# A change to a kernel

A Trainium2 kernel in raw Bass. Each change is traced through the code before it is run; then its result is given, and at the end why.

## The inputs

From the reference program:

~~~python
kernel_name = 'mk_vit_tower_d2_tok_img768_r4_90d567'
~~~

The reference program's inputs, by name, type and shape:

~~~text
x: float32 [64, 3, 224, 224]
L0_tok_W: float32 [192, 768]
L0_tok_b: float32 [192]
L0_tok_class_token: float32 [1, 192]
L0_tok_pos_embed: float32 [197, 192]
L0_attn_proj_w: float32 [192, 192]
L0_attn_proj_b: float32 [192]
L0_ffn_w_fc: float32 [768, 192]
L0_ffn_b_fc: float32 [768]
L0_ffn_w_proj: float32 [192, 768]
L0_ffn_b_proj: float32 [192]
L0_ffn_alpha_e: float32 [3]
L0_ffn_alpha_r: float32 [3]
L1_attn_W_qkv: float32 [192, 2304]
L1_attn_W_0: float32 [768, 192]
L1_ffn_w1: float32 [768, 192]
L1_ffn_b1: float32 [768]
L1_ffn_alpha_w1: float32 [768]
L1_ffn_alpha_a1: float32 [192]
L1_ffn_w2: float32 [192, 768]
L1_ffn_b2: float32 [192]
L1_ffn_alpha_w2: float32 [192]
L1_ffn_alpha_a2: float32 [768]
~~~

## The kernel

This version passes the check below. Parts that the changes do not touch are left out, as marked.

~~~python
from contextlib import ExitStack
import numpy as np
import concourse.bass as bass
from concourse import mybir
F32 = mybir.dt.float32
F16 = mybir.dt.float16
BF16 = mybir.dt.bfloat16
I32 = mybir.dt.int32
ALU = mybir.AluOpType
ACT = mybir.ActivationFunctionType
AX = mybir.AxisListType
P = 128
D = 192
KH = 96
LO = D - P
PATCH_K = 6
SEQ = 197
TAIL = SEQ - P
ROWS = (P, TAIL)
COLS = (slice(0, P), slice(P, SEQ))
HID = 768
HC = HID // P
HEADS = 12
DH = 64
PAIRS = HEADS // 2
NQ = 64
NK = SEQ - NQ
# ... lines 28 to 32 left out
QK_SCALE = 0.25
PARTS = ((0, 0), (0, 1), (1, 0))
FIRST = P - TAIL
REST = TAIL - FIRST
LEFT_PAIRS = P // REST
EMBED_CHOICES = (96, 144, 192)
RATIO_CHOICES = (2, 3, 4)
def build(nc, A, out):
    n_img = A["x"].shape[0]
    with ExitStack() as ctx:
        def sb(name, shape, dt=F32):
            return ctx.enter_context(nc.sbuf_tensor(name, shape, dt))
        S = {
            "h": sb("h", [P, n_img, 2, D]),
            "stats": sb("stats", [P, n_img * 2, 6]),
            "mean": sb("mean", [P, n_img * 2]),
            "moments": sb("moments", [P, n_img * 2, 2]),
            "shift": sb("shift", [P, n_img * 2]),
            "growth": sb("growth", [P, n_img * 2]),
            "rstd": sb("rstd", [P, n_img * 2]),
            "ident": sb("ident", [P, P]),
# ... lines 54 to 56 left out
            "pb": sb("pb", [P, D]),
            "fc": sb("fc", [P, 2, 2, HID], F16),
            "fc_bias": sb("fc_bias", [P, HC]),
            "fp": sb("fp", [P, 2, HC, D], F16),
            "fp_bias": sb("fp_bias", [P, D]),
            "wqkv": sb("wqkv", [P, 2, 2, 3 * HID], F16),
            "wo": sb("wo", [P, 2, HC, D], F16),
            "q1": sb("q1", [KH, 2, HID], BF16),
            "q2": sb("q2", [P, HC, D], F16),
# ... lines 66 to 81 left out
def left_tiles(n_img):
    pairs = n_img // 2
# ... lines 84 to 86 left out
def left_hidden(h):
    return h[:].rearrange("p i c d -> p (i c d)").bitcast(F16).rearrange("p (i s) -> p i s", s=4 * D)[:, :, 2 * D:2 * D + 2 * PAIRS * REST]
def stacked_products(w, x):
    high, both, low = (x[:, k] for k in range(3))
    return [(w[:, 0, 0], high), (w[:, 0, 0], low), (w[:, 1, 0], high), (w[:, 0, 1], both), (w[:, 1, 1], both)]
# ... lines 92 to 102 stand in the diff
    def ps(name, shape, dt=F32):
        return ctx.enter_context(nc.psum_tensor(name, shape, dt))
    def sem(name):
        return ctx.enter_context(nc.semaphore(name))
    return sb, ps, sem
def ahead(s):
    return s.count("'") - s.count("^")
def later(value):
    return not (isinstance(value, int) and value <= 0)
def rounds(eng, order, count, step, after=None, first=1):
    after = after or {}
    shifts = [ahead(s) for s in order]
# ... lines 115 to 134 left out
def embed_attend(nc, A, S, n_img):
    h, RAW_FROM, RAW_SIZE = S["h"], 50, 13 * 2 * D
    count = n_img // 2
    SP = SEQ + 1
# ... lines 139 to 141 left out
    PE_ORDER = ("E1 t^^^^ x^^^ j^^^^^ m^^^^ E0' s^^^").split()
    ACT_ORDER = ("h1 n^^^ k^^^^ x^^^ h0' e^^^^ g^^^^^").split()
    DVE_ORDER = ("b1^ r^ i^^^^^ s^^^^^^^ f^^^^^^ m^^^^ x^^^ a0 p^^^^ b0 o^^^^^ t^^^^ a1").split()
    POOL_ORDER = ("l00 l01 l02 l10 l11 q1^ q2^ q3^ q4^ q5^ l12 q6^ q7^ q8^ q9^ q10^ "
                 "q11^ q12^ q13^ q14^ q15^").split()
    with ExitStack() as ctx:
        sb, ps, sem = stage_tools(nc, ctx)
# ... lines 149 to 153 left out
        used = [0]
# ... lines 155 to 175 left out
        EDGES = sorted({r * e for r in RATIO_CHOICES for e in EMBED_CHOICES})
        SPANS = [slice(lo, hi) for lo, hi in zip([0] + EDGES, EDGES)]
        part = raw(P, 3, len(EDGES))
# ... lines 179 to 182 left out
        m1, m2 = S["mean_a1"], S["mean_a2"]
# ... lines 184 to 191 left out
        xn = [sb(f"xn{b}", [P, 2, 2, D]) for b in range(2)]
        xs = [sb(f"xs{b}", [P, 2, 2, 2, D], F16) for b in range(2)]
        xt = [sb(f"xt{b}", [KH, 2, 2, 2, SP], F16) for b in range(2)]
        pr = [sb(f"pr{b}", [P, NK]) for b in range(2)]
        prs = [sb(f"prs{b}", [P, 2, NK], F16) for b in range(2)]
        pt = [sb(f"pt{b}", [P, 2, 2 * P], F16) for b in range(2)]
        o = [sb(f"o{b}", [P, 3, 2, NQ], F16) for b in range(2)]
        two_of = lambda name, *shape: [sb(f"{name}{b}", [P, *shape]) for b in range(2)]
        mx, nmx, rsum, rinv = two_of("mx", 1), two_of("nmx", 1), two_of("rsum", 1), two_of("rinv", 1)
        st = two_of("st", 4, 6)
        mv = sb("mv", [P, 2, 4, 2])
        var, halved, negated, t2, y, rstd, my, zero, eps, minus_half, three_halves, unit = (
# ... lines 204 to 306 left out
                def copy(dst, src):
                    return nc.scalar.activation(dst, src, ACT.Copy)
# ... lines 309 to 382 left out
                def work(n):
                    keep_working(t, n, spare, tok_w[:, 0, 0, 0:P], tok_w[:, 0, 0:2, :])
# ... lines 385 to 521 left out
                            last = v.scalar_tensor_tensor(out=S["fc"][:, 1, k, span], in0=r_fc[:, k, span], scalar=coef[:, k, n:n + 1],
                                                          in1=S["fc"][:, 0, k, span], op0=ALU.mult, op1=ALU.subtract)
# ... lines 524 to 527 left out
                    then(v.tensor_tensor(S["fp"][:, 1], r_fp[:], S["fp"][:, 0], ALU.subtract))
# ... lines 529 to 611 left out
                then(v.tensor_copy(pb_high[:], S["pb"][:]))
                then(v.tensor_tensor(pb_rest[:], S["pb"][:], pb_high[:], ALU.subtract))
                then(v.tensor_scalar(pb_row[:], pb_high[:], S["ident"][:, 0:1], None, ALU.mult))
                v.scalar_tensor_tensor(out=pb_two[:], in0=pb_rest[:], scalar=S["ident"][:, 1:2], in1=pb_row[:], op0=ALU.mult, op1=ALU.add)\
# ... lines 616 to 621 left out
def norm_tables(nc, sb, sem, S, tag, keys=False):
    n = S["mean"].shape[1]
    tmp = [sb(f"{tag}_tmp{k}", [P, n])[:] for k in range(3)] if keys else [S["shift"][:], S["growth"][:], S["moments"][:, :, 0]]
    step, root_ready = sem(f"{tag}_step"), sem(f"{tag}_root_ready")
# ... lines 626 to 628 left out
    half = D / 2
# ... lines 630 to 662 left out
    pairs = 2 * turns
# ... lines 664 to 668 left out
    end = turns - (1 + deepest) // 2
# ... lines 670 to 678 left out
def mlp_0(nc, A, S, n_img):
    h, hl, mean, rstd = S["h"], left_tokens(S), S["mean"], S["rstd"]
    count = n_img // 2
    PAIR = 2 * SEQ
    QKV_PART = 3 * HID // 2
    PE_ORDER = "U T' D^".split()
    ACT_ORDER = "g0 g1 h0 g2 h1 g3 h2 g4 h3 g5 h4 h5 c' u''".split()
    DVE_ORDER = "n' w0 w1 w2 w3 w4 w5 x' f^".split()
    with ExitStack() as ctx:
        sb, ps, sem = stage_tools(nc, ctx)
        xn = [sb(f"m_xn{b}", [P, 2, 2, 2 * P]) for b in range(2)]
        xt = [sb(f"m_xt{b}", [P, 3, PAIR], F16) for b in range(2)]
# ... lines 691 to 701 left out
        m1, m2 = S["mean_a1"], S["mean_a2"]
# ... lines 703 to 705 left out
        (keys_added, xn_made, turned, xt_hi, xt_split, fc_made, gelu_made, hid_hi, hid_split, made_y, bias_added, h_done) = map(sem, (
            "m_keys_added", "m_xn_made", "m_turned", "m_xt_hi", "m_xt_split", "m_fc_made", "m_gelu_made", "m_hid_hi", "m_hid_split", "m_made_y",
            "m_bias_added", "m_h_done"))
        (quantised_loaded, qkv_loaded, wo_loaded, step, keys_scaled, weights_hi, quantised_done, qkv_done) = map(sem, (
            "m_quantised_loaded", "m_qkv_loaded", "m_wo_loaded", "m_step", "m_keys_scaled", "m_weights_hi", "m_quantised_done", "m_qkv_done"))
        norm_v, norm_s = norm_tables(nc, sb, sem, S, "n1", keys=True)
        quantised_loads = [(r_w1, A["w1"]), (a_w1, A["alpha_w1_rows"]), (a_w1c, A["alpha_w1_cols"]), (r_w2, A["w2"]), (a_w2, A["alpha_w2"])]
        with nc.Block() as block:
            @block.sync
            def _(sp):
                for dst, src in quantised_loads:
                    sp.dma_start(dst, src).then_inc(quantised_loaded, 16)
                for p in range(count):
                    if p == 16:
                        sp.wait_ge(quantised_done, 1)
                        for k in range(2):
                            sp.dma_start(r_qkv[:, k], A["wqkv"][:, k]).then_inc(qkv_loaded, 16)
                    if p == 22:
                        sp.wait_ge(qkv_done, 1)
                        sp.dma_start(r_wo, A["wo"]).then_inc(wo_loaded, 16)
                    m, row = divmod(p, LEFT_PAIRS)
                    sp.wait_ge(h_done, p + 1)
                    sp.dma_start(h[TAIL:P, 2 * p, 1, :], h[0:FIRST, 2 * p + 1, 1, :]).then_inc(S["moved"], 16)
                    sp.dma_start(hl[row * REST:(row + 1) * REST, m, :], h[FIRST:TAIL, 2 * p + 1, 1, :]).then_inc(S["moved"], 16)
            @block.vector
            def _(dve):
                v = nc.vector
                done = [0]
                def then(ins):
                    done[0] += 1
                    ins.then_inc(step, 1)
                    dve.wait_ge(step, done[0])
# ... lines 738 to 746 left out
                def invert_rows(n):
                    part = slice(n * HID // 4, (n + 1) * HID // 4)
# ... lines 749 to 765 left out
                b, rows, picked = S["q2_bias"], S["bias_rows"], S["picked"]
# ... lines 767 to 784 left out
                    then(v.tensor_tensor(S["wo"][:, 1], r_wo[:], S["wo"][:, 0], ALU.subtract))
                def low_qkv(n):
                    k, part = n // 2, slice((n % 2) * QKV_PART, (n % 2 + 1) * QKV_PART)
# ... lines 788 to 793 left out
                def job(s, p, like):
                    b, kind = like % 2, s[0]
                    if kind == "n":
                        dve.wait_ge(keys_added, p + 1)
                        if later(p - 1):
# ... lines 799 to 805 stand in the diff
                        v.tensor_tensor(xt[b][:, 2, :], bank_x[0][:, 0:PAIR], xt[b][:, 0, :], ALU.subtract)
                        v.tensor_tensor(xt[b][LO:P, 1, :], bank_x[1][LO:P, 0:PAIR], xt[b][LO:P, 1, :], ALU.subtract).then_inc(xt_split, 1)
                    elif kind == "w":
                        f = int(s[1])
                        dve.wait_ge(hid_hi, HC * p + f + 1)
                        v.tensor_tensor(hid[b][:, 1, f, :], act_out[(2 * b + f) % 4][:], hid[b][:, 0, f, :], ALU.subtract).then_inc(hid_split, 1)
# ... lines 812 to 840 left out
            def _(act):
                def copy(dst, src):
                    return nc.scalar.activation(dst, src, ACT.Copy)
                def scale_keys(k):
                    keys = r_qkv[:, :, 0:2 * HID].rearrange("p k (n g t) -> p k n g t", g=2, t=P)
                    def make():
                        act.wait_ge(qkv_loaded, 32)
                        nc.scalar.activation(keys[:, k, :, 1], keys[:, k, :, 1], ACT.Copy, scale=KEY_SCALE).then_inc(keys_scaled, 1)
                    return make
                def high_qkv(n):
                    k, part = n // 2, slice((n % 2) * QKV_PART, (n % 2 + 1) * QKV_PART)
                    def make():
                        act.wait_ge(keys_scaled, k + 1)
                        copy(S["wqkv"][:, 0, k, part], r_qkv[:, k, part]).then_inc(weights_hi, 1)
                    return make
                def high_wo():
                    act.wait_ge(wo_loaded, 16)
                    copy(S["wo"][:, 0], r_wo).then_inc(weights_hi, 1)
                def job(s, p, like):
# ... lines 860 to 866 left out
                    elif kind == "c":
                        act.wait_ge(turned, p + 1)
# ... lines 869 to 878 left out
                    else:
                        f = int(s[1])
                        act.wait_ge(gelu_made, HC * p + f + 1)
                        copy(hid[b][:, 0, f, :], act_out[(2 * b + f) % 4][:]).then_inc(hid_hi, 1)
# ... lines 883 to 885 left out
            def _(pe):
                t = nc.tensor
                def work(n, r):
                    keep_working(t, n, bank_h[r][:, 0:PAIR], S["fc"][:, 0, 0, 0:P], S["fc"][:, 0, 0, 0:PAIR])
                def job(s, p, like):
                    b = like % 2
                    if s == "T":
# ... lines 893 to 902 left out
                        last.then_inc(turned, 1)
# ... lines 904 to 915 left out
                    else:
# ... lines 917 to 919 left out
                        for m in range(2):
                            for c in range(2):
                                lo = m * SEQ + c * P
                                for f in range(HC):
                                    for j, (pa, pb) in enumerate(PARTS):
                                        last = t.matmul(bank_y[m][0:ROWS[c], c * D:(c + 1) * D], hid[b][:, pa, f, lo:lo + ROWS[c]],
                                                        S["fp"][:, pb, f, :], start=(f == 0 and j == 0), stop=(f == HC - 1 and j == 2))
                        last.then_inc(made_y, 1)
                rounds(pe, PE_ORDER, count, job, first=2)
                work(13, 0)
def attention_1(nc, S, n_img):
# ... lines 931 to 944 stand in the diff
        return s.count("'") - s.count("^")
# ... lines 946 to 952 stand in the diff
            while at >= 0:
                if 0 <= i - back + ahead(JOBS[at]) < n_img:
                    return JOBS[at], ahead(JOBS[at]) - back - ahead(s)
                at -= 2
            at += len(JOBS)
        return None
    def later(value):
# ... lines 960 to 995 stand in the diff
        norm_v, norm_s = norm_tables(nc, sb, sem, S, "n2")
        def own(odd):
# ... lines 998 to 1006 stand in the diff
        def left(s, img):
            return {"x": (xt_split, img + 1), "q": (qk_split, PAIRS * img + number(s) + 1), "v": (v_split, 4 * img + number(s) + 1),
                    "w": (h_updated, img + 1)}[s[0]]
        def run(eng, order, step):
            shifts = [ahead(s) for s in order]
            def round_of(i, like):
# ... lines 1013 to 1019 stand in the diff
            for i in range(-max(shifts), first):
                round_of(i, i)
            if turns:
                with eng.Fori(0, turns) as u:
                    round_of(2 * u + first, first)
                    round_of(2 * u + first + 1, first + 1)
            for i in range(first + 2 * turns, n_img - min(shifts)):
                round_of(i, i)
        with nc.Block() as block:
            @block.tensor
# ... lines 1030 to 1041 stand in the diff
                def step(s, kind, n, img, like, odd):
                    if s in JOBS:
                        out, before, job_made = banks[:, job_bank(kind, n), :], job_before(s, like), made(s, img)[0]
# ... lines 1045 to 1053 stand in the diff
                        m = last_left[kind, n]
# ... lines 1055 to 1061 stand in the diff
                            x, one, lo = xn[0:ROWS[c], c, :], S["ident"][0:ROWS[c], 0:ROWS[c]], at(c, odd)
                            t.transpose(out[:, lo:lo + ROWS[c]], x[:, 0:P], one)
                            last = t.transpose(out[:, SEQ + lo:SEQ + lo + ROWS[c]], x[:, P:2 * P], one)
                        last.then_inc(job_made, 1)
# ... lines 1066 to 1072 left out
                    elif kind == "v":
                        pe.wait_ge(xt_split, img + 1)
                        c, col = n % 2, 2 * HID + (n // 2) * VH
                        for j, (w, x) in enumerate(stacked_products(S["wqkv"], xt)):
# ... lines 1077 to 1103 stand in the diff
                            pe.wait_ge(ot_split, 3 * img + n // 2 - 1)
                        b, lo = (odd + n // 2) % 2, (n % 2) * SEQ
                        for kc in range(2):
                            for j, (pa, pb) in enumerate(PARTS):
                                for e in range(2):
# ... lines 1109 to 1115 stand in the diff
                        pe.wait_ge(ot_split, 3 * (img + 1))
                        for m, lo in enumerate((P, 2 * SEQ - P) if odd else (0,)):
                            for f in range(PAIRS):
                                for j, (pa, pb) in enumerate(PARTS):
                                    last = t.matmul(out[:, m * D:(m + 1) * D], ot[:, pa, f, lo:lo + P], S["wo"][:, pb, f, :],
# ... lines 1121 to 1130 stand in the diff
                def copy(dst, src):
                    return nc.scalar.activation(dst, src, ACT.Copy)
                def step(s, kind, n, img, like, odd):
                    if kind in "xqv":
                        k = job_bank(kind, n)
                        act.wait_ge(*made(s, img))
                    if kind == "x":
                        if later(img):
                            act.wait_ge(q_ready, PAIRS * img)
# ... lines 1140 to 1148 stand in the diff
                            act.wait_ge(mixed, PAIRS * (img - 2) + 3 * (n // 2) + 3)
                        c, col = n % 2, (n // 2) * VH
                        copy(val[odd][0:ROWS[c], 0, c, col:col + VH], banks[0:ROWS[c], k, 0:VH]).then_inc(v_hi, 1)
                    elif kind == "e":
# ... lines 1153 to 1174 stand in the diff
                            act.wait_ge(w_ready, img - odd)
                        if n == 0 and odd and later(img - 1):
# ... lines 1177 to 1188 stand in the diff
            @block.vector
            def _(dve):
                v = nc.vector
                norm_v(dve)
                for r in range(2):
                    last = v.memset(rsum[r][:], 1.0)
                last.then_inc(filled, 1)
                dve.wait_ge(filled, 1)
                def low(dst, src, high):
                    return v.tensor_tensor(dst, src, high, ALU.subtract)
                def step(s, kind, n, img, like, odd):
                    if kind in "xqvw":
                        k = job_bank(kind, n)
                    if kind == "n":
# ... lines 1203 to 1209 stand in the diff
                        low(xt[:, 2], banks[:, k, 0:SEQ], xt[:, 0])
# ... lines 1211 to 1240 stand in the diff
                            ot[:, 0, 2 * n:2 * n + 2, own(odd)]).then_inc(ot_split, 1)
                    elif kind == "w":
# ... lines 1243 to 1250 stand in the diff
                            last = v.tensor_tensor(h[:, i, c, :], banks[:, k, m * D:(m + 1) * D], h[:, i, c, :], ALU.add)
                        last.then_inc(h_updated, 1)
                        dve.wait_ge(h_updated, img + 1)
                        for i, c in tiles:
                            v.bn_stats(S["stats"][:, 2 * i + c, :], h[:, i, c, :])
                def add_left(m, y):
                    x = hl[0:rows_left[m], m, :]
                    dve.wait_ge(left_ready, m + 1)
                    v.tensor_tensor(x, y[0:rows_left[m]], x, ALU.add).then_inc(left_added, 1)
# ... lines 1260 to 1281 stand in the diff
                                pool.wait_ge(moved, 16 * MOVES)
                            pool.wait_ge(ot_split, 3 * (img + 1))
                            nc.gpsimd.tensor_copy(ol[:, img, :].rearrange("p (k t) -> p k t", t=REST),
                                                  ot[:, :, :, 2 * P:2 * P + REST].rearrange("p a f t -> p (a f) t")).then_inc(left_taken, 2)
                        return
                    pool.wait_ge(inverted, PAIRS * img + n + 1)
                    for c in range(2):
                        p = pr[n % 3][0:ROWS[c], c]
# ... lines 1290 to 1296 stand in the diff
    GROUP = 4
    WIDE = GROUP * P
    tiles = [(p, k) for p in range(n_img // 2) for k in range(3)]
    groups = [tiles[k:k + GROUP] for k in range(0, len(tiles), GROUP)]
# ... lines 1301 to 1303 left out
    def rows(tile):
# ... lines 1305 to 1313 left out
    def halves(g):
        n = len(groups[g])
        return [(lo, min(lo + 2, n), rows(groups[g][lo])) for lo in range(0, n, 2)]
    def pieces(tile):
        if tile[0] == "left":
            pairs = range(n_img // 2)[tile[1] * LEFT_PAIRS:(tile[1] + 1) * LEFT_PAIRS]
# ... lines 1320 to 1326 left out
    with ExitStack() as ctx:
        sb, ps, sem = stage_tools(nc, ctx)
        xn = [sb(f"z_xn{b}", [P, GROUP, D]) for b in range(2)]
        xq = [sb(f"z_xq{b}", [P, GROUP, D], BF16) for b in range(2)]
        xt = [sb(f"z_xt{b}", [KH, 2, WIDE], BF16) for b in range(2)]
# ... lines 1332 to 1338 left out
        stored = [sem(f"z_stored{b}") for b in range(2)]
        (xn_made, quantised, turned, xt_done, fc_made, gelu_made, clipped, hid_done, made_y, scaled, h_done, scaled_rstd) = map(sem, (
            "z_xn_made", "z_quantised", "z_turned", "z_xt_done", "z_fc_made", "z_gelu_made", "z_clipped", "z_hid_done",
            "z_made_y", "z_scaled", "z_h_done", "z_scaled_rstd"))
        norm_v, norm_s = norm_tables(nc, sb, sem, S, "n3")
# ... lines 1344 to 1350 left out
        with nc.Block() as block:
            @block.vector
            def _(dve):
# ... lines 1354 to 1369 left out
                def take_turned_x(g):
                    n = starts(g)[-1]
                    dve.wait_ge(turned, g + 1)
                    v.tensor_scalar(xt[g % 2][:, :, 0:n], bank_x[:, :, 0:n], 7.0, -8.0, ALU.min, ALU.max).then_inc(xt_done, 1)
# ... lines 1374 to 1391 left out
            def _(pool):
                slots = h[:].rearrange("p i c d -> p (i c) d")
# ... lines 1394 to 1443 left out
                def work(n):
                    keep_working(t, n, bank_h[0][:, 0:2 * SEQ], S["q1"][:, 0, 0:P], S["q1"][:, 0, 0:2 * SEQ])
# ... lines 1446 to 1493 left out
    def rows(a, m=P):
        return np.broadcast_to(a.reshape(1, -1), (m, a.size))
    qkv = f["L1_attn_W_qkv"].reshape(D, DH, 3, HEADS).transpose(0, 2, 3, 1)
    qk = qkv[:, 0:2].reshape(D, 2, PAIRS, P).transpose(0, 2, 1, 3).reshape(D, 2 * HID)
# ... lines 1498 to 1526 left out
def kernel(**inputs):
# ... lines 1528 to 1532 left out
    for name, a in laid_out(inputs).items():
        a = np.ascontiguousarray(a)
        arrays[f"in_{name}"] = a
        A[name] = nc.dram_tensor(f"in_{name}", a.shape, mybir.dt.from_np(a.dtype), kind="ExternalInput").ap()
# ... lines 1537 to 1541 left out
~~~

## The check

Each version is built for the chip and then run in the instruction-level simulator with its race detector on. The run must end, and the outputs must be finite and agree with the reference within bounds. A version can fail by a data race, a semaphore race, a deadlock, NaN or inf, wrong values, a read of memory that it has not written, or a refusal by the build. The simulator fills memory that was never written with NaN and refuses most reads of bytes that still belong to an earlier tile.

## Change 1, to the kernel above

~~~diff
--- before.py
+++ after.py
@@ -92,11 +92,11 @@
 def keep_working(t, n, bank, w, x):
     for _ in range(n):
         t.matmul(bank, w, x, start=True, stop=True)
-def normalise_twice(nc, S, dst, j, rows, i, c):
+def normalise_twice(eng, S, dst, j, rows, i, c):
     h, scalars = S["h"], [S[k][0:rows, bass.ds(j, 1)] for k in ("mean", "rstd")]
-    nc.vector.tensor_scalar(dst[:, 0:P], h[0:rows, i, c, 0:P], *scalars, ALU.subtract, ALU.mult)
+    eng.tensor_scalar(dst[:, 0:P], h[0:rows, i, c, 0:P], *scalars, ALU.subtract, ALU.mult)
     twice = h[0:rows, i, c, P:D].unsqueeze(1).to_broadcast([rows, 2, LO])
-    return nc.vector.tensor_scalar(dst[:, P:2 * P].rearrange("p (a b) -> p a b", a=2), twice, *scalars, ALU.subtract, ALU.mult)
+    return eng.tensor_scalar(dst[:, P:2 * P].rearrange("p (a b) -> p a b", a=2), twice, *scalars, ALU.subtract, ALU.mult)
 def stage_tools(nc, ctx):
     def sb(name, shape, dt=F32):
         return ctx.enter_context(nc.sbuf_tensor(name, shape, dt))
@@ -799,7 +799,7 @@
                             dve.wait_ge(turned, p - 1)
                         for m in range(2):
                             for c in range(2):
-                                last = normalise_twice(nc, S, xn[b][0:ROWS[c], m, c], 4 * p + 2 * m + c, ROWS[c], 2 * p + m, c)
+                                last = normalise_twice(nc.vector, S, xn[b][0:ROWS[c], m, c], 4 * p + 2 * m + c, ROWS[c], 2 * p + m, c)
                         last.then_inc(xn_made, 1)
                     elif kind == "x":
                         dve.wait_ge(xt_hi, p + 1)
@@ -931,14 +931,15 @@
     h = S["h"]
     assert KEY_SCALE * QK_SCALE * QK_SCALE == float(DH) ** -0.5
     VH = 2 * D
-    PE_ORDER = ("s1 t5^ q0' m4^ q1' t0 s2 m5^ q2' q3' s3 m0 q4' t1 "
-                "s4 w^ t2 s5 q5' v0' t3 m1 v1' v2' s0' t4 x'' v3' "
-                "m2 m3").split()
-    ACT_ORDER = ("o0^ v2 t4^ e0 x' v3 t5^ o1^ e1 q0' t0 q1' e2 q2' "
-                "q3' o2^ e3 t1 q4' e4 t2 q5' v0' t3 e5 v1'").split()
-    DVE_ORDER = ("t3^ v1 v2 m0 r5^ t4^ o0^ r0 x' m1 v3 t5^ o1^ q0' "
-                "m2 q1' r1 t0 q2' r2 m3 o2^ q3' m4 t1 n'' q4' r3 "
-                "w^ r4 t2 q5' m5 v0'").split()
+    FLIP_ROWS = (P, TAIL + 11)
+    QUERIES = sum(FLIP_ROWS)
+    PE_ORDER = ("s1 q0' m3^ q1' s2 m4^ q2' s3 m5^ q3' v0' s4 m0 q4' s5 v1' w^ m1 "
+                "v2' q5' s0' m2 v3' x''").split()
+    ACT_ORDER = ("e0 h4^ e1 q0' q1' o1^ h5^ e2 q2' h0 e3 q3' v0' o2^ h1 e4 q4' v1' "
+                 "h2 e5 v2' o0 q5' h3 v3' x''").split()
+    DVE_ORDER = ("m1 r0 l4^ q0' m2 r1 q1' o1^ m3 r2 q2' l0 m4 r3 q3' v0' o2^ l1 n'' "
+                 "m5 r4 q4' v1' w^ v2' o0 m0' r5 q5' l3 v3' x''").split()
+    POOL_ORDER = ("p0 l5^ p1 p2 k^ p3 p4 l2 p5").split()
     JOBS = [s for s in PE_ORDER if s[0] in "xqvw"]
     assert len(JOBS) % 2 == 0
     def ahead(s):
@@ -946,7 +947,7 @@
     def number(s):
         return int(s[1]) if s[1:2].isdigit() else 0
     def job_bank(kind, n):
-        return 2 + [(s[0], number(s)) for s in JOBS].index((kind, n)) % 2
+        return [(s[0], number(s)) for s in JOBS].index((kind, n)) % 2
     def job_before(s, i):
         at = JOBS.index(s) - 2
         for back in range(3):
@@ -960,36 +961,38 @@
         return not (isinstance(value, int) and value <= 0)
     with ExitStack() as ctx:
         sb, ps, sem = stage_tools(nc, ctx)
-        spare = [S[used][:].rearrange(form)[:, 8 * SEQ:] for used, form in (("fc", "p a b n -> p (a b n)"), ("fp", "p a f d -> p (a f d)"))]
-        xn = spare[0][:, 0:8 * P].bitcast(F32).rearrange("p (c d) -> p c d", c=2)
-        xt = spare[1][:, 0:3 * SEQ].rearrange("p (k t) -> p k t", k=3)
-        qk = sb("b_qk", [P, 2, 2, PAIRS, SEQ], F16)
-        kst = sb("b_kst", [P, 2, PAIRS, SEQ], F16)
-        qst = sb("b_qst", [P, 2, 2, PAIRS, SEQ], F16)
+        TILE = 8 * QUERIES
+        homes = [S[used][:].rearrange(form) for used, form in (("fc", "p a b n -> p (a b n)"), ("fp", "p a f d -> p (a f d)"))]
+        xn = homes[0][:, TILE:TILE + 8 * P].bitcast(F32).rearrange("p (c d) -> p c d", c=2)
+        xt = homes[1][:, TILE:TILE + 3 * SEQ].rearrange("p (k t) -> p k t", k=3)
+        qk = sb("b_qk", [P, PAIRS, 2, 2, SEQ], F16)
         val = [sb(f"b_val{r}", [P, 2, 2, HID], F16) for r in range(2)]
         pr = [sb(f"b_pr{r}", [P, 2, 2, SEQ]) for r in range(3)]
-        pt = [sb(f"b_pt{r}", [P, 2, 2, 2 * SEQ], F16) for r in range(2)]
-        for used, form in (("fc", "p a b n -> p (a b n)"), ("fp", "p a f d -> p (a f d)")):
-            pt.append(S[used][:].rearrange(form)[:, 0:8 * SEQ].rearrange("p (a b t) -> p a b t", a=2, b=2))
+        halves = [sb(f"b_halves{r}", [P, 2, 2, 2, 2 * P], F16) for r in range(3)]
+        pt = [sb(f"b_pt{r}", [P, 2, 2, 2, QUERIES], F16) for r in range(2)]
+        for home in homes:
+            pt.append(home[:, 0:TILE].rearrange("p (a e k t) -> p a e k t", a=2, e=2, k=2))
         ot = sb("b_ot", [P, 2, PAIRS, 2 * SEQ], F16)
-        small = [spare[0][:, k:k + 8].bitcast(F32).rearrange("p (c e) -> p c e", c=2) for k in range(8 * P, 8 * P + 48, 8)]
+        small = [homes[0][:, k:k + 8].bitcast(F32).rearrange("p (c e) -> p c e", c=2) for k in range(TILE + 8 * P, TILE + 8 * P + 48, 8)]
         nmx, rsum, rinv = small[0:2], small[2:4], small[4:6]
         rows_left, hl, ol = left_tiles(n_img), left_tokens(S), left_hidden(h)
         assert len(rows_left) == 3 and n_img % 2 == 0
         MOVES = 2 * (n_img // 2)
-        banks = ps("b_banks", [P, 4, 512])
-        bank_t = ps("b_bank_t", [P, 2, 512])
+        banks = ps("b_banks", [P, 2, 512])
+        scores = [ps(f"b_scores{r}", [P, 2, 512]) for r in range(2)]
         bank_o = ps("b_bank_o", [P, 2, 512])
-        stacked = [sem(f"b_stacked{a}") for a in range(2)]
-        STACK = 16 * 8
-        ready = [sem(f"b_ready{c}") for c in range(2)]
+        flipped = [sem(f"b_flipped{r}") for r in range(3)]
+        low_by_v, low_by_p = sem("b_low_by_v"), sem("b_low_by_p")
+        ready = sem("b_ready")
         max_made = [sem(f"b_max_made{c}") for c in range(2)]
         freed = [sem(f"b_freed{c}") for c in range(2)]
         (xn_made, xt_hi, xt_split, qk_hi, qk_split, v_hi, v_split, inverted, prob_made,
-         t_ready, pt_hi, pt_split, mixed, ot_hi, ot_split, filled, x_ready, q_ready, v_ready, w_ready, h_updated) = map(sem, (
+         high_made, mixed, ot_hi, ot_split, filled, cleared, x_ready, q_ready, v_ready, w_ready, h_updated) = map(sem, (
              "b_xn_made", "b_xt_hi", "b_xt_split", "b_qk_hi", "b_qk_split", "b_v_hi", "b_v_split",
-             "b_inverted", "b_prob_made", "b_t_ready", "b_pt_hi", "b_pt_split", "b_mixed", "b_ot_hi",
-             "b_ot_split", "b_filled", "b_x_ready", "b_q_ready", "b_v_ready", "b_w_ready", "b_h_updated"))
+             "b_inverted", "b_prob_made", "b_high_made", "b_mixed", "b_ot_hi",
+             "b_ot_split", "b_filled", "b_cleared", "b_x_ready", "b_q_ready", "b_v_ready", "b_w_ready", "b_h_updated"))
+        LOW_ON_POOL = sorted(number(s) for s in POOL_ORDER if s[0] == "l")
+        LOW_ON_VECTOR = [n for n in range(PAIRS) if n not in LOW_ON_POOL]
         moved = S["moved"]
         left_taken, left_gathered, left_ready, left_added = map(sem, (
             "b_left_taken", "b_left_gathered", "b_left_ready", "b_left_added"))
@@ -998,9 +1001,14 @@
             return slice(odd * SEQ, (odd + 1) * SEQ)
         def at(c, odd):
             return (0, P)[c] if not odd else (TAIL, 0)[c]
-        gathered = qk[:].rearrange("p a g n t -> p (a g n t)")[:, 0:2 * PAIRS * sum(rows_left)].rearrange("p (k t) -> p k t", k=2 * PAIRS)
-        def left_columns(m):
-            return slice(sum(rows_left[0:m]), sum(rows_left[0:m + 1]))
+        slots = [qk[:, 2 * m:2 * m + 2].rearrange("p n a g t -> p (n a g t)") for m in range(3)]
+        gathered = [slots[m][:, 0:2 * PAIRS * rows].rearrange("p (k t) -> p k t", t=rows) for m, rows in enumerate(rows_left)]
+        def low_made(img, n, c):
+            before, n = divmod(n, PAIRS)
+            signal, by = (low_by_p, LOW_ON_POOL) if n in LOW_ON_POOL else (low_by_v, LOW_ON_VECTOR)
+            return signal, 2 * len(by) * (img + before) + 2 * by.index(n) + c + 1
+        def turned(img, n):
+            return flipped[n % 3], 32 * (2 * img + n // 3 + 1)
         def made(s, img):
             return {"x": (x_ready, img + 1), "q": (q_ready, PAIRS * img + number(s) + 1), "v": (v_ready, 4 * img + number(s) + 1),
                     "w": (w_ready, img + 1)}[s[0]]
@@ -1013,7 +1021,7 @@
                 for s in order:
                     if 0 <= like + ahead(s) < n_img:
                         step(s, s[0], number(s), i + ahead(s), like, (like + ahead(s)) % 2)
-            first, end = 1 - min(shifts), n_img - max(shifts)
+            first, end = max(2, 1 - min(shifts)), n_img - max(shifts)
             turns = max(0, (end - first) // 2)
             if turns < 2:
                 turns = 0
@@ -1030,12 +1038,12 @@
             def _(pe):
                 t = nc.tensor
                 first_steps = {("x", 0): 36, ("q", 0): 7, ("s", 0): 8}
-                last_steps = {("t", 5): 3, ("w", 0): 6}
-                last_left = {("t", 3): 0, ("t", 4): 1}
+                last_steps = {("m", 5): 12, ("w", 0): 6}
+                last_left = {("m", 3): 0, ("m", 4): 1}
                 def mix_left(m, out):
                     for f in range(PAIRS):
                         for j, (pa, pb) in enumerate(PARTS):
-                            last = t.matmul(out, gathered[:, pa * PAIRS + f, left_columns(m)], S["wo"][:, pb, f, :], start=(f == 0 and j == 0), stop=(f == PAIRS - 1 and j == 2))
+                            last = t.matmul(out, gathered[m][:, pa * PAIRS + f, :], S["wo"][:, pb, f, :], start=(f == 0 and j == 0), stop=(f == PAIRS - 1 and j == 2))
                     last.then_inc(left_ready, 1)
                 def work(n, bank):
                     keep_working(t, n, bank[:, 0:2 * SEQ], S["wqkv"][:, 0, 0, 0:P], S["wqkv"][:, 0, 0, 0:2 * SEQ])
@@ -1045,9 +1053,9 @@
                         if before:
                             pe.wait_ge(*left(before[0], img + before[1]))
                     if isinstance(img, int) and img == 0 and (kind, n) in first_steps:
-                        work(first_steps[kind, n], out if s in JOBS else banks[:, 0])
+                        work(first_steps[kind, n], out if s in JOBS else scores[1][:, 0])
                     if isinstance(img, int) and img == n_img - 1 and (kind, n) in last_steps:
-                        if kind == "t":
+                        if kind == "m":
                             pe.wait_ge(h_updated, img)
                         work(last_steps[kind, n], banks[:, job_bank("w", 0)])
                     if isinstance(img, int) and img == n_img - 1 and (kind, n) in last_left:
@@ -1055,7 +1063,7 @@
                         pe.wait_ge(qk_split, PAIRS * n_img)
                         pe.wait_ge(v_split, 4 * n_img)
                         pe.wait_ge(left_gathered, m + 1)
-                        mix_left(m, banks[0:rows_left[m], 5 - job_bank("w", 0), m * D:(m + 1) * D])
+                        mix_left(m, banks[0:rows_left[m], 1 - job_bank("w", 0), m * D:(m + 1) * D])
                     if kind == "x":
                         pe.wait_ge(xn_made, img + 1)
                         for c in range(2):
@@ -1077,27 +1085,19 @@
                             last = t.matmul(out[0:ROWS[c], 0:VH], x[:, COLS[c]], w[:, col:col + VH], start=(j == 0), stop=(j == 4))
                         last.then_inc(job_made, 1)
                     elif kind == "s":
-                        pe.wait_ge(stacked[n // 3], STACK * (img + 1))
+                        pe.wait_ge(qk_split, PAIRS * img + n + 1)
                         for c in range(2):
-                            if later(PAIRS * img + n):
-                                pe.wait_ge(freed[c], PAIRS * img + n)
-                            for e in range(2):
-                                for part in range(2):
-                                    last = t.matmul(banks[0:ROWS[c], c, e * SEQ:(e + 1) * SEQ], qst[:, part, e, n, COLS[c]],
-                                                    kst[:, e, n, :], start=(part == 0), stop=(part == 1))
-                            last.then_inc(ready[c], 1)
-                    elif kind == "t":
-                        pe.wait_ge(prob_made, PAIRS * img + n + 1)
-                        if later(PAIRS * img + n):
-                            pe.wait_ge(pt_split, PAIRS * img + n)
-                        for kc in range(2):
-                            for e in range(2):
-                                for c in range(2):
-                                    last = t.transpose(bank_t[0:ROWS[kc], kc, e * SEQ + c * P:e * SEQ + c * P + ROWS[c]],
-                                                       pr[n % 3][0:ROWS[c], c, e, COLS[kc]], S["ident"][0:ROWS[c], 0:ROWS[c]])
-                            last.then_inc(t_ready, 1)
+                            if later(PAIRS * img + n - 1):
+                                pe.wait_ge(freed[c], PAIRS * img + n - 1)
+                        for turn in range(2):
+                            for j, (pa, pb) in enumerate(PARTS):
+                                for e in range(2):
+                                    rows, c = slice(e * DH, (e + 1) * DH), (e + turn) % 2
+                                    last = t.matmul(scores[n % 2][0:ROWS[c], c, e * SEQ:(e + 1) * SEQ], qk[rows, n, pa, 0, COLS[c]],
+                                                    qk[rows, n, pb, 1, :], start=(j == 0), stop=(j == 2))
+                        last.then_inc(ready, 1)
                     elif kind == "m":
-                        pe.wait_ge(pt_split, PAIRS * img + n + 1)
+                        pe.wait_ge(*turned(img, n))
                         if n in (0, 3):
                             pe.wait_ge(v_split, 4 * img + (2 if n == 0 else 4))
                         if n % 2 == 0 and later(3 * img + n // 2 - 1):
@@ -1109,7 +1109,7 @@
                                     head = 2 * n + e
                                     last = t.matmul(bank_o[e * DH:(e + 1) * DH, b, lo:lo + SEQ],
                                                     val[odd][0:ROWS[kc], pa, kc, head * DH:(head + 1) * DH],
-                                                    pt[(2 * odd + n) % 4][0:ROWS[kc], pb, kc, e * SEQ:(e + 1) * SEQ],
+                                                    pt[(2 * odd + n) % 4][0:ROWS[kc], pb, e, kc, 0:SEQ],
                                                     start=(kc == 0 and j == 0), stop=(kc == 1 and j == 2))
                         last.then_inc(mixed, 1)
                     elif kind == "w":
@@ -1121,10 +1121,11 @@
                                                     start=(f == 0 and j == 0), stop=(f == PAIRS - 1 and j == 2))
                         last.then_inc(job_made, 1)
                 run(pe, PE_ORDER, step)
-                pe.wait_ge(pt_split, PAIRS * n_img)
+                for c in range(2):
+                    pe.wait_ge(freed[c], PAIRS * n_img)
                 pe.wait_ge(left_gathered, 3)
-                mix_left(2, bank_t[0:rows_left[2], 0, 0:D])
-                work(3, bank_t[:, 1])
+                mix_left(2, scores[0][0:rows_left[2], 0, 0:D])
+                work(3, scores[1][:, 1])
             @block.scalar
             def _(act):
                 norm_s(act)
@@ -1140,9 +1141,9 @@
                             act.wait_ge(v_ready, 4 * img)
                         copy(xt[:, 0:2], banks[:, k, 0:2 * SEQ].rearrange("p (h t) -> p h t", h=2)).then_inc(xt_hi, 1)
                     elif kind == "q":
-                        if n % 3 == 0 and later(img):
-                            act.wait_ge(stacked[n // 3], STACK * img)
-                        nc.scalar.activation(qk[:, 0, :, n], banks[:, k, 0:2 * SEQ].rearrange("p (g t) -> p g t", g=2), ACT.Copy,
+                        if later(img):
+                            act.wait_ge(ready, PAIRS * (img - 1) + n + 1)
+                        nc.scalar.activation(qk[:, n, 0], banks[:, k, 0:2 * SEQ].rearrange("p (g t) -> p g t", g=2), ACT.Copy,
                                              scale=QK_SCALE).then_inc(qk_hi, 1)
                     elif kind == "v":
                         if n % 2 == 0 and later(PAIRS * (img - 2) + 3):
@@ -1153,22 +1154,22 @@
                         if later(PAIRS * img + n - 1):
                             act.wait_ge(inverted, PAIRS * img + n - 1)
                         if later(PAIRS * img + n - 2):
-                            act.wait_ge(t_ready, 2 * (PAIRS * img + n - 2))
+                            act.wait_ge(*low_made(img, n - 3, 1))
                         for c in range(2):
                             act.wait_ge(max_made[c], PAIRS * img + n + 1)
                             for e in range(2):
-                                last = nc.scalar.activation(pr[n % 3][0:ROWS[c], c, e, :], banks[0:ROWS[c], c, e * SEQ:(e + 1) * SEQ],
+                                last = nc.scalar.activation(pr[n % 3][0:ROWS[c], c, e, :], scores[n % 2][0:ROWS[c], c, e * SEQ:(e + 1) * SEQ],
                                                             ACT.Exp, bias=nmx[n % 2][0:ROWS[c], c, e:e + 1],
                                                             accum_out=rsum[n % 2][0:ROWS[c], c, e:e + 1])
                             last.then_inc(freed[c], 1)
                         if isinstance(img, int) and img == n_img - 1 and n in (2, 3):
                             gather_left(n - 2)
-                    elif kind == "t":
-                        if later(PAIRS * img + n - 3):
-                            act.wait_ge(mixed, PAIRS * img + n - 3)
-                        for kc in range(2):
-                            act.wait_ge(t_ready, 2 * (PAIRS * img + n) + kc + 1)
-                            copy(pt[(2 * odd + n) % 4][0:ROWS[kc], 0, kc, :], bank_t[0:ROWS[kc], kc, 0:2 * SEQ]).then_inc(pt_hi, 1)
+                    elif kind == "h":
+                        act.wait_ge(prob_made, PAIRS * img + n + 1)
+                        if later(PAIRS * img + n - 2):
+                            act.wait_ge(*turned(img, n - 3))
+                        for c in range(2):
+                            copy(halves[n % 3][0:ROWS[c], c, 0, :, 0:SEQ], pr[n % 3][0:ROWS[c], c]).then_inc(high_made, 1)
                     elif kind == "o":
                         act.wait_ge(mixed, PAIRS * img + 2 * n + 2)
                         if n == 0 and later(img - odd):
@@ -1177,12 +1178,9 @@
                             act.wait_ge(left_taken, img - 1)
                         copy(ot[:, 0, 2 * n:2 * n + 2, own(odd)], bank_o[:, (odd + n) % 2, 0:2 * SEQ].rearrange("p (f t) -> p f t", f=2)).then_inc(ot_hi, 1)
                 def gather_left(m):
-                    at, pairs = left_columns(m), range(n_img // 2)[m * LEFT_PAIRS:(m + 1) * LEFT_PAIRS]
-                    if m == 0:
-                        for a in range(2):
-                            act.wait_ge(stacked[a], STACK * n_img)
+                    pairs = range(n_img // 2)[m * LEFT_PAIRS:(m + 1) * LEFT_PAIRS]
                     act.wait_ge(left_taken, 2 * pairs[-1] + 2)
-                    copy(gathered[:, :, at].rearrange("p k (i t) -> p k i t", t=REST),
+                    copy(gathered[m].rearrange("p k (i t) -> p k i t", t=REST),
                          ol[:, 2 * pairs[0] + 1:2 * pairs[-1] + 2:2, :].rearrange("p i (k t) -> p k i t", t=REST)).then_inc(left_gathered, 1)
                 run(act, ACT_ORDER, step)
                 gather_left(2)
@@ -1203,7 +1201,7 @@
                         if later(img):
                             dve.wait_ge(x_ready, img)
                         for c in range(2):
-                            last = normalise_twice(nc, S, xn[0:ROWS[c], c], 2 * img + c, ROWS[c], img, c)
+                            last = normalise_twice(nc.vector, S, xn[0:ROWS[c], c], 2 * img + c, ROWS[c], img, c)
                         last.then_inc(xn_made, 1)
                     elif kind == "x":
                         dve.wait_ge(xt_hi, img + 1)
@@ -1211,30 +1209,28 @@
                         low(xt[LO:P, 1], banks[LO:P, k, SEQ:2 * SEQ], xt[LO:P, 1]).then_inc(xt_split, 1)
                     elif kind == "q":
                         dve.wait_ge(qk_hi, PAIRS * img + n + 1)
-                        if n % 3 == 2 and later(img):
-                            dve.wait_ge(ready[1], PAIRS * (img - 1) + n + 1)
-                        v.scalar_tensor_tensor(out=qk[:, 1, :, n], in0=banks[:, k, 0:2 * SEQ].rearrange("p (g t) -> p g t", g=2), scalar=QK_SCALE,
-                                               in1=qk[:, 0, :, n], op0=ALU.mult, op1=ALU.subtract).then_inc(qk_split, 1)
+                        v.scalar_tensor_tensor(out=qk[:, n, 1], in0=banks[:, k, 0:2 * SEQ].rearrange("p (g t) -> p g t", g=2), scalar=QK_SCALE,
+                                               in1=qk[:, n, 0], op0=ALU.mult, op1=ALU.subtract).then_inc(qk_split, 1)
                     elif kind == "v":
                         dve.wait_ge(v_hi, 4 * img + n + 1)
                         c, col = n % 2, (n // 2) * VH
                         low(val[odd][0:ROWS[c], 1, c, col:col + VH], banks[0:ROWS[c], k, 0:VH],
                             val[odd][0:ROWS[c], 0, c, col:col + VH]).then_inc(v_split, 1)
                     elif kind == "m":
+                        dve.wait_ge(ready, PAIRS * img + n + 1)
                         for c in range(2):
-                            dve.wait_ge(ready[c], PAIRS * img + n + 1)
-                            v.reduce_max(nmx[n % 2][0:ROWS[c], c, :], banks[0:ROWS[c], c, 0:2 * SEQ].rearrange("p (e t) -> p e t", e=2),
+                            v.reduce_max(nmx[n % 2][0:ROWS[c], c, :], scores[n % 2][0:ROWS[c], c, 0:2 * SEQ].rearrange("p (e t) -> p e t", e=2),
                                          AX.X, negate=True).then_inc(max_made[c], 1)
                     elif kind == "r":
                         if later(PAIRS * img + n - 1):
                             dve.wait_ge(prob_made, PAIRS * img + n - 1)
                         dve.wait_ge(freed[1], PAIRS * img + n + 1)
                         v.reciprocal(rinv[n % 2][:], rsum[n % 2][:]).then_inc(inverted, 1)
-                    elif kind == "t":
-                        for kc in range(2):
-                            dve.wait_ge(pt_hi, 2 * (PAIRS * img + n) + kc + 1)
-                            last = low(pt[(2 * odd + n) % 4][0:ROWS[kc], 1, kc, :], bank_t[0:ROWS[kc], kc, 0:2 * SEQ], pt[(2 * odd + n) % 4][0:ROWS[kc], 0, kc, :])
-                        last.then_inc(pt_split, 1)
+                    elif kind == "l":
+                        for c in range(2):
+                            dve.wait_ge(high_made, 2 * (PAIRS * img + n) + c + 1)
+                            low(halves[n % 3][0:ROWS[c], c, 1, :, 0:SEQ], pr[n % 3][0:ROWS[c], c],
+                                halves[n % 3][0:ROWS[c], c, 0, :, 0:SEQ]).then_inc(low_by_v, 1)
                     elif kind == "o":
                         dve.wait_ge(ot_hi, 3 * img + n + 1)
                         low(ot[:, 1, 2 * n:2 * n + 2, own(odd)], bank_o[:, (odd + n) % 2, 0:2 * SEQ].rearrange("p (f t) -> p f t", f=2),
@@ -1243,8 +1239,8 @@
                         if isinstance(img, int) and img == 0:
                             dve.wait_ge(moved, 16 * MOVES)
                         if isinstance(img, int) and img == n_img - 1:
-                            add_left(0, banks[:, 5 - k, 0:D])
-                            add_left(1, banks[:, 5 - k, D:2 * D])
+                            add_left(0, banks[:, 1 - k, 0:D])
+                            add_left(1, banks[:, 1 - k, D:2 * D])
                         dve.wait_ge(*made(s, img))
                         tiles = ((img - 1, 1), (img, 0)) if odd else ((img, 0),)
                         for m, (i, c) in enumerate(tiles):
@@ -1260,22 +1256,34 @@
                     dve.wait_ge(left_added, m + 1)
                     v.bn_stats(S["stats"][0:rows_left[m], 4 * m + 3, :], x)
                 run(dve, DVE_ORDER, step)
-                add_left(2, bank_t[:, 0, 0:D])
+                add_left(2, scores[0][:, 0, 0:D])
             @block.sync
             def _(sp):
-                def step(s, kind, a, img, like, odd):
-                    sp.wait_ge(qk_split, PAIRS * img + 3 * a + 3)
-                    pairs = slice(3 * a, 3 * a + 3)
-                    for e in range(2):
-                        head = slice(e * DH, (e + 1) * DH)
-                        for half in range(2):
-                            rows = slice(half * DH, (half + 1) * DH)
-                            sp.dma_start(qst[rows, :, e, pairs, :], qk[head, :, 0, pairs, :]).then_inc(stacked[a], 16)
-                            sp.dma_start(kst[rows, e, pairs, :], qk[head, half, 1, pairs, :]).then_inc(stacked[a], 16)
-                run(sp, ["d0", "d1"], step)
+                def step(n, img, odd):
+                    for c in range(2):
+                        sp.wait_ge(*low_made(img, n, c))
+                        if later(PAIRS * img + n - 3):
+                            sp.wait_ge(mixed, PAIRS * img + n - 3)
+                        at, rows = c * P, FLIP_ROWS[c]
+                        sp.dma_start_transpose(pt[(2 * odd + n) % 4][:, :, :, :, at:at + rows].rearrange("p a e k t -> p (a e k) t"),
+                                               halves[n % 3][0:rows, c].rearrange("p a e k -> p (a e k)")).then_inc(flipped[n % 3], 16)
+                for img in range(n_img):
+                    for n in range(PAIRS):
+                        step(n, img, img % 2)
             @block.gpsimd
             def _(pool):
+                for r in range(3):
+                    last = nc.gpsimd.memset(halves[r][:], 0.0)
+                last.then_inc(cleared, 1)
+                pool.wait_ge(cleared, 1)
+                pool.wait_ge(filled, 1)
                 def step(s, kind, n, img, like, odd):
+                    if kind == "l":
+                        for c in range(2):
+                            pool.wait_ge(high_made, 2 * (PAIRS * img + n) + c + 1)
+                            nc.gpsimd.tensor_tensor(halves[n % 3][0:ROWS[c], c, 1, :, 0:SEQ], pr[n % 3][0:ROWS[c], c],
+                                                    halves[n % 3][0:ROWS[c], c, 0, :, 0:SEQ], ALU.subtract).then_inc(low_by_p, 1)
+                        return
                     if kind == "k":
                         if odd:
                             if isinstance(img, int) and img == 1:
@@ -1290,7 +1298,7 @@
                         inv = rinv[n % 2][0:ROWS[c], c, :].unsqueeze(2).to_broadcast([ROWS[c], 2, SEQ])
                         last = nc.gpsimd.tensor_tensor(p, p, inv, ALU.mult)
                     last.then_inc(prob_made, 1)
-                run(pool, "p0 p1 p2 p3 k^ p4 p5".split(), step)
+                run(pool, POOL_ORDER, step)
 def mlp_1(nc, S, out, n_img):
     h, mean, rstd = S["h"], S["mean"], S["rstd"]
     hl, rows_left = left_tokens(S), left_tiles(n_img)
~~~

### Trace

1. The diff in order.
- `normalise_twice` takes an engine; both printed callers pass `nc.vector`.
- New orders, `FLIP_ROWS`, `QUERIES`, and `job_bank` giving banks 0 and 1.
- Buffers: `kst` and `qst` go. `qk` is re-laid, and `halves` (3) and `pt` (2 plus 2 homes) are new. PSUM is now `banks`, `scores` and `bank_o`.
- Semaphores: `flipped`, `low_by_v`, `low_by_p`, one `ready`, `high_made`, `cleared`.
- `s` on PE uses 64-row halves, and `t` is replaced by `h` (scalar), `l` (vector or gpsimd) and transposing DMAs on sync.
- `gathered` is split into three slots, and the left tiles use `banks` and `scores`.

2. Space. Removed per partition: `kst` 4728, `qst` 9456, old `pt` 6304, in all 20488 bytes. Added: `halves` 3*4096 = 12288 and `pt` 2*3328 = 6656, in all 18944. PSUM is 2+4+2 = 8 banks. In the homes, TILE = 8*208 = 1664. The fc home has 3072 elements and `small` ends at 1664+1024+48 = 2736. The fp home has 2304 and `xt` ends at 1664+591 = 2255. All fit.

3. Transposing DMA shapes. FLIP_ROWS = (128, 80), both multiples of 16. The source is [rows, 1024] in fp16 and the destination is [128, 8, rows]. The column offsets are 0 and 256 bytes in rows of 416 bytes, all multiples of 32. The Trainium skill asks for a 2-byte dtype, partitions in 16s, an SBUF destination and an SP or ACT queue, and all of these hold. Source column (a e kc p) lands at `pt[p, a, e, kc, t]`, which is what `pt[...][0:ROWS[kc], pb, e, kc, 0:SEQ]` reads. Only sync transposes, so there is one transposing stream.

4. Are the padding bytes written? Columns 197..255 and rows 69..79 of c=1 come from `memset(halves[r][:], 0.0)`. The pool waits on `cleared` before any `p`; `h` waits `prob_made`, and `l` waits `high_made`. Each flip follows a low. Closed.

5. Slot reuse of `halves`. `h` at n waits `turned(img, n - 3)`. For n=0, -3 // 3 = -1 gives 32*(2*img), the second flip pair of that slot in the previous image. For n=3 it is 32*(2*img+1). Could a later DMA on the same semaphore fill the count early? The flip at n+3 needs `low_made(n+3)`, hence `h` at n+3, hence the full count. It cannot.

6. `pt` slots. The flat index 6*img+n modulo 4 equals (2*odd+n)%4. The flip waits `mixed >= flat-3`, so the user at flat-4 is finished.

7. `low_made`. The pool handles [2,5] and runs `l5^` then `l2`; vector handles [0,1,3,4] and runs `l4^ l0 l1 l3`. Counts run in index order: image 1's l2 has c=1 at 4+0+2 = 6, after image 0's l5 at 3 and 4. With n-3 = -3, divmod gives (-1, 3), correctly the previous image. `e` thus waits for the lows that last read `pr[n % 3]`; their `high_made` wait covers the scalar reads and the pool product.

8. Scores and statistics. `s` waits `freed >= flat-1`, so `e` at flat-2 has read `scores[n % 2]` and `nmx[n % 2]`. The vector maximum waits `ready`, and exp waits `max_made[c]`, so each bank has one engine at a time. `r` waits `prob_made >= flat-1`, covering `rinv`.

9. Could row tiles collide in `s`? With c = (e+turn)%2, the two 64-row tiles go to different banks within a turn. At the turn boundary, e=1, c=1, j=2 is followed by e=0, c=1, j=0: a different row tile, same bank. The Trainium skill says matmuls start and complete in program order, but also that different row tiles may not write one bank at once. The code has no wait there, so a hardware hazard stays open. Both accesses are on one engine, in issue order and on disjoint columns. For values, the second start clears bits only after the first group has finished.

10. `qk` reuse. Scalar `q` waits `ready >= 6*(img-1)+n+1`, and the vector low follows `qk_hi`. `s` waits `qk_split` of its own pair.

11. Does the new order deadlock? Steady round i:
- e0 needs l3 of i-1, which is done. s1 needs e5 of i-1. r0 needs e0. l4^ needs h4^, before e1, and e1 needs l4^: fine.
- m3^ on PE uses flip 3; o1^ then h5^ proceed. The pool's l5^ follows and e2 needs it, fine.
- e3 needs l0; vector reaches it after m3, r2, q2', all fed by PE s3, e2 and scalar q2', and h0 precedes e3.
- e4 needs l1, behind o2^, which needs m5^, which needs flip 5 and l5^; all earlier.
- e5 needs l2; the pool first does p3 and p4, needing r3 and r4, hence e4 only. h2 precedes e5.
- w^ needs o2^ and q4' split. q5' needs h_updated, from vector's w^ before v2'. s0' needs e4. m2 needs flip 2. o0 needs m1. x'' follows q5'.
Every wait points backward; the first rounds only drop steps.

12. Last image. `gather_left(0)` at e2 overwrites pairs 0 and 1 after `ready` for s2; `gather_left(1)` at e3 takes pairs 2 and 3; the last comes after e5. Slot size is 1576 against at most 1536. JOBS put w in bank 1, so the left sums use bank 0 after all `qk_split` and `v_split`. Vector reads them in w^, after o2^, hence after m5, so no mix is still writing bank 0. The tail mix waits `freed` at 6*n_img before `scores[0]`.

13. The pool's `moved` test for image 1 meets a loop index in round 2. Its k^ waits ot_split 6, which vector makes after w of image 0, where `moved` was waited on. Closed.

14. Weighing: no ordering, count or shape fault remains in the printed lines. The riskiest new access is the transposing write to `pt`, closed by `mixed >= flat-3` and `turned`. The residual doubt is the turn boundary of step 9 and the builder's acceptance of the 3-D transpose destination. The forecast is a pass.

Verdict before the run: it passes the check (chance of passing: 75 in 100).

### Result

The version failed with a data race.

~~~text
PsumBankConflict: PSUM bank conflict (core 0): PE WRITE(b_scores0) and the earlier PE WRITE(b_scores0) both use PSUM bank 3, partitions 0-31, and nothing orders them: the earlier instruction is PE instruction #7777 and engine PE is only synchronized with PE instructions through #7748. PSUM collision: two Tensor Engine matmuls from different row tiles (stationary operands at SBUF partitions 64 and 0, tiling mode 64x128) write the same PSUM bank quadrant (partitions 0-68 and 0-68) without ordering. The PE array runs different row tiles of one tiling mode concurrently; on trn2 this is NRT error 1004 (PSUM_COLLISION) at 4 or more fp32 columns per matmul and silently wrong sums at 1-2 columns.
Prior Instruction I-6900 :  PE Matmult out=[dt.float32@b_scores0_set+709:[[1024, 69], [1, 197]]] in=[dt.float16@b_qk_set+302789:[[4728, 64], [1, 197]], dt.float16@b_qk_set+303114:[[4728, 64], [1, 69]]] start_tensor_calc=False stop_tensor_calc=True tile_size=(64, 128) tile_position=(64, 0) 
Current Instruction I-6901 :  PE Matmult out=[dt.float32@b_scores0_set+512:[[1024, 69], [1, 197]]] in=[dt.float16@b_qk_set+197:[[4728, 64], [1, 197]], dt.float16@b_qk_set+128:[[4728, 64], [1, 69]]] start_tensor_calc=True stop_tensor_calc=False tile_size=(64, 128) tile_position=(0, 0) 
~~~

## Trying a fix

Step 9 found it: prior I-6900 (offset +709, row tile 64) is e=1, c=1, j=2 of turn 0; current I-6901 (offset +512, row tile 0) opens turn 1 in bank 3. Turn 1 must wait for turn 0 to complete; bank 2 needs the same wait.

~~~diff
--- before.py
+++ after.py
@@ -984,5 +984,5 @@
         flipped = [sem(f"b_flipped{r}") for r in range(3)]
         low_by_v, low_by_p = sem("b_low_by_v"), sem("b_low_by_p")
-        ready = sem("b_ready")
+        ready, turn_made = sem("b_ready"), sem("b_turn_made")
         max_made = [sem(f"b_max_made{c}") for c in range(2)]
         freed = [sem(f"b_freed{c}") for c in range(2)]
@@ -1096,4 +1096,7 @@
                                     last = t.matmul(scores[n % 2][0:ROWS[c], c, e * SEQ:(e + 1) * SEQ], qk[rows, n, pa, 0, COLS[c]],
                                                     qk[rows, n, pb, 1, :], start=(j == 0), stop=(j == 2))
+                            if turn == 0:
+                                last.then_inc(turn_made, 1)
+                                pe.wait_ge(turn_made, PAIRS * img + n + 1)
                         last.then_inc(ready, 1)
                     elif kind == "m":
~~~

Each s raises the new semaphore once, so the count is PAIRS * img + n + 1. Matmuls complete in order, so that one increment covers both banks of turn 0. The next s on these banks waits on freed, whose chain includes ready. No deadlock arises, since PE waits only for its own issued work. One more semaphore is needed. The main risk is a fault that the early stop hid, in the transposes or the new orders. Chance of passing: 77 in 100.

The patched version passed the check.

The run confirms that the wait between the turns cures the fault; the patched version was not run on a chip. The row tiles of the two heads may still overlap within a turn. What is given up is the overlap of the end of turn 0 with the start of turn 1.

## Why change 1 failed

The rule that decides the case is in the Trainium skill's PSUM page: different row tiles may not write one PSUM bank at the same time, and software must order them. Queue order and disjoint columns do not.

The fault is real on a chip: the page gives error 1004 from 4 fp32 columns per matmul, and these writes have 197.

The earlier kernel used full-height stacked `qst` and `kst`, so its `s` had no row tiles.

The trace in hindsight. Step 9 found the pair, cited the rule, and wrote that "The code has no wait there". It then set against this "Both accesses are on one engine, in issue order and on disjoint columns", as if that weighed against the rule. By the rule neither issue order nor disjoint columns could close the question. Its last sentence, that the second start clears bits "only after the first group has finished", rests on an order that the code did not supply. The check refuses such a pair whatever the values, so the open hazard should have made the verdict a failure.

Step 14's "no ordering, count or shape fault remains" contradicts step 9's own open hazard, which the same step then calls a "residual doubt". It also named the transposing write to `pt` as the riskiest new access, although step 9 had left only the row tiles open. The other doubt named there, the builder's acceptance of the transpose destination, is settled by the pass of the patched version, which keeps those lines.

To carry over. When a change issues matmuls on different row tiles, list the PSUM bank and quadrants of each matmul across loop boundaries. Two different row tiles of one tiling mode that write one bank and quadrant can collide, despite the shared queue and disjoint columns, unless the second write is made to wait until the first has completed.
